# A change to a kernel

A Trainium2 kernel in Tile for eight cores. Each change is traced through the code before it is run; then its result is given, and at the end why.

## The inputs

From the reference program:

~~~python
kernel_name = 'mk_xattn_ffn_d1_seqx_r8_7290b5'
~~~

The reference program's inputs, by name, type and shape, before any split over the cores:

~~~text
x: bfloat16 [64, 64, 128]
ctx_1024: bfloat16 [64, 64, 128]
L0_xattn_ln_g: bfloat16 [128]
L0_xattn_ln_b: bfloat16 [128]
L0_xattn_cln_g: bfloat16 [128]
L0_xattn_cln_b: bfloat16 [128]
L0_xattn_Wq: bfloat16 [128, 1024]
L0_xattn_Wkv: bfloat16 [128, 128]
L0_xattn_Wo: bfloat16 [1024, 128]
L0_xattn_Wff1: bfloat16 [128, 1024]
L0_xattn_Wff2: bfloat16 [512, 128]
L0_ffn_ln1_g: bfloat16 [128]
L0_ffn_ln1_b: bfloat16 [128]
L0_ffn_ln2_g: bfloat16 [128]
L0_ffn_ln2_b: bfloat16 [128]
L0_ffn_wq: bfloat16 [128, 128]
L0_ffn_bq: bfloat16 [128]
L0_ffn_wk: bfloat16 [128, 128]
L0_ffn_bk: bfloat16 [128]
L0_ffn_wv: bfloat16 [128, 128]
L0_ffn_bv: bfloat16 [128]
L0_ffn_wo: bfloat16 [128, 128]
L0_ffn_bo: bfloat16 [128]
L0_ffn_gate_w: bfloat16 [128, 8]
L0_ffn_gate_b: bfloat16 [8]
L0_ffn_w1: bfloat16 [8, 128, 512]
L0_ffn_b1: bfloat16 [8, 512]
L0_ffn_w2: bfloat16 [8, 512, 128]
L0_ffn_b2: bfloat16 [8, 128]
~~~

## The kernel

This version passes the check below. Parts that the changes do not touch are left out, as marked.

~~~python
import numpy as np
from concourse import bass, mybir
F32 = mybir.dt.float32
BF16 = mybir.dt.bfloat16
ACTF = mybir.ActivationFunctionType
ALU = mybir.AluOpType
AX = mybir.AxisListType
EPS = 1e-5
ET = mybir.EngineType
MAN = {ET.PE, ET.Activation, ET.DVE, ET.Pool}
ENGS = (ET.PE, ET.Activation, ET.DVE, ET.Pool, ET.SP)
SH = ("core_a", "core_b", "hbm")
def _rearr(a, pat, sizes):
    def parse(t):
        groups, cur = [], None
        for tok in t.replace("(", " ( ").replace(")", " ) ").split():
            if tok == "(":
                cur = []
            elif tok == ")":
                groups.append(cur)
                cur = None
            elif cur is None:
# ... lines 23 to 41 left out
    for g in right:
# ... lines 43 to 45 left out
        out.append(n)
    return a.reshape(out)
class Buf:
    def __init__(self, make, shape, dtype, tag=None):
        self.make, self.real, self.shape, self.dtype, self.tag = make, None, shape, dtype, tag
        self.free = int(np.prod(shape[1:]))
        self.writer = np.full((4, self.free), -1, dtype=np.int32)
        self.readers = []
        self.users = set()
        if tag is None:
            self.real = make()
    def tile(self):
        if self.real is None:
            self.real = self.make()
        return self.real
    def __getitem__(self, key):
        idx = np.arange(self.free).reshape([1] + list(self.shape[1:]))
        return View(self, (), idx, 0, self.shape[0])[key]
class View:
    def __init__(self, buf, ops, idx, p0, p1):
        self.buf, self.ops, self.idx, self.p0, self.p1 = buf, ops, idx, p0, p1
    def __getitem__(self, key):
        k = key if isinstance(key, tuple) else (key,)
        f, p0, p1 = k[0], self.p0, self.p1
        if f.start is not None or f.stop is not None:
            p0, p1 = self.p0 + (f.start or 0), (self.p0 + f.stop if f.stop is not None else p1)
        return View(self.buf, self.ops + (("__getitem__", (key,), {}),), self.idx[(slice(None),) + k[1:]], p0, p1)
    def rearrange(self, pat, **kw):
        return View(self.buf, self.ops + (("rearrange", (pat,), kw),), _rearr(self.idx, pat, kw), self.p0, self.p1)
    def unsqueeze(self, d):
        return View(self.buf, self.ops + (("unsqueeze", (d,), {}),), np.expand_dims(self.idx, d), self.p0, self.p1)
    def broadcast_to(self, shape):
        return View(self.buf, self.ops + (("broadcast_to", (shape,), {}),),
                    np.broadcast_to(self.idx, [1] + list(shape[1:])), self.p0, self.p1)
    def ap(self):
        a = self.buf.tile()
        for name, args, kw in self.ops:
            a = getattr(a, name)(*args, **kw)
        return a
    def mask(self):
        m = np.zeros((4, self.buf.free), dtype=bool)
        m[self.p0 // 32:(self.p1 + 31) // 32, self.idx.reshape(-1)] = True
        return m
    def n(self):
        return int(np.prod(self.idx.shape))
def raw(x):
    return x.ap() if isinstance(x, View) else x
class Op:
    __slots__ = ("eng", "fn", "dur", "deps", "done", "mode", "bufs", "bias", "t0", "cols", "conc", "grp", "n")
class Recorder:
    LAT, SAME, phase = {"PE": 0.2, "ACT": 0.19, "DVE": 0.17, "Pool": 0.1}, {"PE": 0.0, "ACT": 0.1, "DVE": 0.12, "Pool": 0.1}, 8.6
    def __init__(self, slots):
        self.log, self.slots, self.ops, self.direct, self.bias, self.ndma, self.tdma = [], slots, [], True, 0.0, 0, 0.0
        self.issued, self.t0, self.cyc, self.grp = 0, 0.0, 0.0007, 0
    def note(self, op, reads, writes):
        i = len(self.ops)
        self.ops.append(op)
        op.t0, op.grp = self.t0, self.grp
        op.deps, op.bufs = set(), set()
        for v in reads:
            m, b = v.mask(), v.buf
            op.deps.update(int(w) for w in np.unique(b.writer[m]) if w >= 0)
            b.readers.append((i, m))
            op.bufs.add(b)
        for v in writes:
            m, b = v.mask(), v.buf
            op.deps.update(int(w) for w in np.unique(b.writer[m]) if w >= 0)
            keep = []
            for r, rm in b.readers:
                if r != i and (rm & m).any():
                    op.deps.add(r)
                    rm = rm & ~m
                    if not rm.any():
                        continue
                keep.append((r, rm))
            b.readers = keep
            b.writer[m] = i
            op.bufs.add(b)
        op.deps.discard(i)
        for b in op.bufs:
            b.users.add(i)
        return i
    def dma(self, eng, out, in_):
        nbytes = out.n() * (out.p1 - out.p0) * 2
        self.ndma += 1
        self.tdma = max(self.tdma, 1.9 + 0.36 * self.ndma) + nbytes / 345e3 + 0.02
        op = Op()
        op.eng, op.fn, op.dur, op.done, op.mode, op.bias = "DMA", None, 0.0, self.tdma, None, 0.0
        self.note(op, [], [out])
        eng.dma_start(out=out.ap(), in_=in_)
    def call(self, eng, dur, reads, fn):
        op = Op()
        op.eng, op.fn, op.dur, op.done, op.mode, op.bias = eng, fn, dur, None, None, self.bias
        self.note(op, reads, [])
    def add(self, eng, real, meth, args, kw):
        def fn():
            getattr(real, meth)(*[raw(a) for a in args], **{k: raw(v) for k, v in kw.items()})
        views = [v for v in list(args) + list(kw.values()) if isinstance(v, View)]
        out = kw["out"] if "out" in kw else args[0]
        reads = [v for v in views if v is not out]
        op = Op()
# ... lines 147 to 150 left out
        if eng == "PE":
            n = out.n()
            rhs = kw["rhs"] if "rhs" in kw else args[1]
            k, m = rhs.p1 - rhs.p0, out.p1 - out.p0
            op.conc = 1.0
            if 16 < k <= 32:
                op.conc, op.mode = 2.2, "q"
            elif m == 64 and n <= 512:
                op.conc, op.mode = 3.6, "h"
            op.cols = n * k / 128
            op.dur = max(self.cyc * 54, self.cyc * n) / op.conc
            op.n = n
        elif eng == "DVE":
            x = 1
            if bf and meth in ("tensor_scalar", "tensor_copy"):
                x = 2 if psum else 4
            elif bf and not psum and meth == "tensor_tensor":
                x = 2
            op.dur = n / 960.0 / x + 0.068 + 0.06 * (sum(isinstance(kw.get(a), View) for a in ("scalar1", "scalar2")))
            if meth == "reciprocal":
                op.dur = 0.065 + 0.00625 * n
        elif eng == "ACT":
            op.dur = n / 1200.0 + (0.052 if psum else 0.093) + 0.09 * (sum(isinstance(kw.get(a), View) for a in ("scale", "bias")))
        else:
            op.dur = 0.35 + 0.16 * n if kw.get("op") == ALU.pow else 0.12 + n * (2.1e-3 if meth == "tensor_tensor" else 0.95e-3)
        self.note(op, reads, [out])
        if self.direct:
            op.done = 0.0
            fn()
    def flush(self, t0=0.0, trials=400, limit=1.3):
        ops, first = self.ops, self.issued
        macro, of = [], {}
        lastpe = None
        for i in range(first, len(ops)):
            o = ops[i]
            if o.done is not None:
                continue
            if o.eng == "PE" and lastpe is not None:
                m = macro[lastpe]
                tgt = [b for b in o.bufs if b.tag is not None and i in b.users and any(u == m[-1] for u in b.users)]
                seen = set().union(*(ops[j].bufs for j in range(m[-1] + 1, i))) if m[-1] + 1 < i else set()
                if tgt and not (seen & set(tgt)) and sum(ops[j].dur for j in m) + o.dur < limit and ops[m[0]].mode == o.mode:
                    m.append(i)
                    of[i] = lastpe
                    continue
            macro.append([i])
# ... lines 197 to 201 left out
        succ = [set() for _ in range(n)]
        dur = [sum(ops[j].dur for j in m) for m in macro]
        ready0 = [t0] * n
        for a, m in enumerate(macro):
            for j in m:
                ready0[a] = max(ready0[a], ops[j].t0)
                for d in ops[j].deps:
                    if d in of:
                        if of[d] != a:
                            preds[a].add(of[d])
                            succ[of[d]].add(a)
                    elif ops[d].done is not None:
                        ready0[a] = max(ready0[a], ops[d].done)
        eng = [ops[m[0]].eng for m in macro]
        path = [0.0] * n
        for a in reversed(range(n)):
            path[a] = dur[a] + max([path[x] + (self.SAME if eng[x] == eng[a] else self.LAT)[eng[a]] for x in succ[a]], default=0.0)
        psum = [[b for b in {b for j in m for b in ops[j].bufs} if b.tag is not None] for m in macro]
        uses = {}
        for a in range(n):
            for b in psum[a]:
                uses[b] = uses.get(b, 0) + 1
        pe = [[(ops[j].n, ops[j].conc, ops[j].cols) for j in m] if eng[a] == "PE" else None for a, m in enumerate(macro)]
        modes = [ops[m[0]].mode or "f" for m in macro]
        grp = [ops[m[0]].grp for m in macro]
        info = (n, eng, dur, preds, succ, ready0, psum, uses, pe, modes, t0)
        rng = np.random.default_rng(3)
        best = None
        for trial in range(trials):
# ... lines 231 to 233 left out
            if trial:
                hold = {0: rng.uniform(0, 1), 1: 0.0, 2: rng.uniform(0, 1)}
                bias = {0: 0.0, 1: rng.uniform(0, 25), 2: rng.uniform(0, 14)}
                if best is not None and trial > trials // 2:
                    bias = {g: v + rng.normal(0, 1.0) for g, v in best[2].items()}
                    noise = best[3] + rng.normal(0, 0.4, n)
                    hold = {g: v * rng.uniform(0.8, 1.2) for g, v in best[4].items()}
                elif trial % 2:
                    noise = rng.normal(0, 1.0, n)
            prio = [path[a] + bias[grp[a]] + noise[a] for a in range(n)]
            res = self.place(info, prio, [hold[grp[a]] * dur[a] for a in range(n)])
            if res is None or (best is not None and res[0] > best[0] + 1.0):
                continue
# ... lines 247 to 257 left out
        self.issued = len(ops)
        return best[0]
    CASES = ((8.6, 3250, 1.0), (7.5, 3400, 1.05), (9.7, 3100, 1.1), (6.4, 3400, 1.0))
    def replay(self, info, order, after, phase, warm, factor):
        n, eng, dur, preds, succ, ready0, psum, uses, pe, modes, t0 = info
        lat = {e: v * factor for e, v in self.LAT.items()}
        same = self.SAME
        free = {"PE": t0, "ACT": t0, "DVE": t0, "Pool": t0}
        fin, cols, streak, mode, TICK = {}, {}, {}, "f", 3.413
        for _, a, _ in sorted(order):
            e = eng[a]
            st = max(free[e], ready0[a])
            for p in preds[a]:
                st = max(st, fin[p] + (same if eng[p] == e else lat)[e])
            for p in after.get(a, ()):
                st = max(st, fin[p] + lat[e])
            d = dur[a]
            if e == "PE":
                if modes[a] != mode:
# ... lines 277 to 279 left out
                if k not in streak:
                    streak[k] = streak.get(k - 1, 0) + 1 if cols.get(k - 1, 0.0) >= warm else 0
                r = 1 / 1200.0 if streak[k] == 0 else (1 / 2400.0 if streak[k] == 1 else 1 / 1950.0)
                d = 0.0
                for nn, cc, cw in pe[a]:
                    d += max(0.026, nn * r / cc)
                    kk = int((st + d + phase) / TICK)
                    cols[kk] = cols.get(kk, 0.0) + cw
            fin[a] = free[e] = st + d
        return max(fin.values())
    def place(self, info, prio, wait):
        n, eng, dur, preds, succ, ready0, psum, uses, pe, modes, t0 = info
        lat, same = self.LAT, self.SAME
        free = {"PE": t0, "ACT": t0, "DVE": t0, "Pool": t0}
        pool = {t: [(t0, -1)] * k for t, k in self.slots.items()}
        after = {}
        held, left = set(), dict(uses)
# ... lines 297 to 304 left out
        TICK = 3.413
        while len(order) < n:
            best = None
            for e, c in avail.items():
                f = free[e]
                pick = None
# ... lines 311 to 360 left out
            for x in succ[a]:
# ... lines 362 to 365 left out
                if npred[x] == 0:
                    avail[eng[x]].append(x)
        return end, order, after
class Eng:
    def __init__(self, rec, name, real):
        self._rec, self._name, self._real = rec, name, real
    def __getattr__(self, meth):
        return lambda *a, **k: self._rec.add(self._name, self._real, meth, a, k)
def input_shard_spec():
    return {"x": (SH, None, None), "ctx_1024": (SH, None, None)}
def kernel(tc, ins, outs):
    nc = tc.nc
    rec = Recorder({"mm": 8})
    V, S, G, T = Eng(rec, "DVE", nc.vector), Eng(rec, "ACT", nc.scalar), Eng(rec, "Pool", nc.gpsimd), Eng(rec, "PE", nc.tensor)
    out = outs[0]
    I = lambda n: ins["L0_" + n]
# ... lines 382 to 385 left out
    ):
        class cp:
            @staticmethod
            def tile(shape, dtype, name):
                return Buf(lambda: sb.tile(shape, dtype, name=name), shape, dtype)
        class rp:
            count = 0
            @staticmethod
            def tile(shape, dtype, name, tag=None, bufs=2):
                if rec.direct:
                    return Buf(lambda: rot.tile(shape, dtype, name=name, tag=tag or name, bufs=bufs), shape, dtype)
                rp.count += 1
                return cp.tile(shape, dtype, f"{name}_{rp.count}")
        wp = cp
        def ps(name, shape=(128, 512), dtype=F32, tag="mm", bufs=2):
            tag = "mm"
            return Buf(lambda: pp.tile(list(shape), dtype, name=name, tag=tag, bufs=rec.slots[tag]), shape, dtype, tag)
        ident = cp.tile([128, 128], BF16, name="ident")
        G.memset(ident[:], 1.0)
        G.affine_select(out=ident[:], in_=ident[:], pattern=[[-1, 128]], compare_op=ALU.is_equal,
                        fill=0.0, base=0, channel_multiplier=1)
        shift = cp.tile([128, 1], F32, name="shift")
        G.memset(shift[:], -32.0)
        onesc = cp.tile([128, 1], BF16, name="onesc")
        G.memset(onesc[:], 1.0)
        mhalf = cp.tile([128, 8], F32, name="mhalf")
        G.memset(mhalf[:], -0.5)
        xs = cp.tile([128, 4, 128], BF16, name="xs")
        cs = cp.tile([128, 4, 128], BF16, name="cs")
# ... lines 415 to 418 left out
        VA = ["xattn_ln_g", "xattn_ln_b", "xattn_cln_g", "xattn_cln_b"]
        VB = ["ffn_ln1_g", "ffn_ln1_b", "ffn_ln2_g", "ffn_ln2_b", "ffn_bq", "ffn_bk", "ffn_bv"]
        vra = cp.tile([4, 128], BF16, name="vra")
# ... lines 422 to 425 left out
        wkv = cp.tile([128, 128], BF16, name="wkv")
        rec.dma(nc.sync, wkv[:], I("xattn_Wkv")[:, :])
        wq1 = cp.tile([128, 1024], BF16, name="wq1")
        rec.dma(nc.sync, wq1[:], I("xattn_Wq")[:, :])
        wf1 = cp.tile([128, 1024], BF16, name="wf1")
        rec.dma(nc.sync, wf1[:], I("xattn_Wff1")[:, :])
        wo1 = cp.tile([128, 8, 128], BF16, name="wo1")
        rec.dma(nc.sync, wo1[:], I("xattn_Wo").rearrange("(c p) n -> p c n", p=128))
        wf2r = cp.tile([128, 4, 128], BF16, name="wf2r")
        rec.dma(nc.sync, wf2r[:], I("xattn_Wff2").rearrange("(p c) n -> p c n", c=4))
        wq2 = cp.tile([128, 128], BF16, name="wq2")
        wk2 = cp.tile([128, 128], BF16, name="wk2")
        wv2 = cp.tile([128, 128], BF16, name="wv2")
        wo2 = cp.tile([128, 128], BF16, name="wo2")
# ... lines 440 to 443 left out
        vrb = cp.tile([7, 128], BF16, name="vrb")
        for i, n in enumerate(VB):
            rec.dma(nc.sync, vrb[i:i + 1, :], I(n).rearrange("(o d) -> o d", o=1))
        bo_r = cp.tile([1, 128], BF16, name="bo_r")
        rec.dma(nc.sync, bo_r[:], I("ffn_bo").rearrange("(o d) -> o d", o=1))
        b1p = cp.tile([128, 512], BF16, name="b1p")
        b2p = cp.tile([128, 128], BF16, name="b2p")
        ohp = cp.tile([128, 512], BF16, name="ohp")
# ... lines 452 to 455 left out
        gb_r = cp.tile([1, 8], BF16, name="gb_r")
        rec.dma(nc.sync, gb_r[:], I("ffn_gate_b").rearrange("(o d) -> o d", o=1))
        gw = cp.tile([128, 8], BF16, name="gw")
        rec.dma(nc.sync, gw[:], I("ffn_gate_w")[:, :])
        w1 = cp.tile([128, 8, 512], BF16, name="w1")
        w2 = cp.tile([128, 8, 4, 128], BF16, name="w2")
        rec.dma(nc.sync, w1[:], I("ffn_w1").rearrange("e d f -> d e f"))
        rec.dma(nc.sync, w2[:], I("ffn_w2").rearrange("e (p c) h -> p e c h", c=4))
        ones1 = cp.tile([1, 128], BF16, name="ones1")
        V.memset(ones1[:], 1.0)
        v1bd = cp.tile([128, 4, 2, 65], BF16, name="v1bd")
        V.memset(v1bd[:], 0.0)
        for b2 in range(2):
            V.memset(v1bd[b2 * 64:(b2 + 1) * 64, :, b2, 64:65], 1.0)
        def vec_cols(rows, names, dst):
            vps = ps("vps", (128, 8), BF16)
            n = len(names)
            T.transpose(vps[:, 0:n], rows[:], ident[0:n, 0:n])
            V.tensor_copy(out=dst[:], in_=vps[:, 0:n])
            return {nm: dst[:, i:i + 1] for i, nm in enumerate(names)}
        def ln_stats(src, hf, name):
            st = rp.tile([128, 2, 6], F32, name="st_" + name, tag="lnst" + str(hf))
            mv = rp.tile([128, 2, 2], F32, name="mv_" + name, tag="lnmv" + str(hf))
            for k in range(2):
                V.bn_stats(out=st[:, k, :], in_=src[:, hf * 2 + k, :])
            for k in range(2):
                V.bn_aggr(out=mv[:, k, :], in_=st[:, k, :])
            return mv
        def rpow(items, hf, name):
            n = len(items)
            w = rp.tile([128, 2 * n], F32, name="w_" + name, tag=f"lnw{name}{hf}")
            r = rp.tile([128, 2 * n], F32, name="r_" + name, tag=f"lnr{name}{hf}")
            for i, (mv, a, b) in enumerate(items):
                V.tensor_scalar(out=w[:, 2 * i:2 * i + 2], in0=mv[:, :, 1], scalar1=a, scalar2=b, op0=ALU.mult, op1=ALU.add)
            G.tensor_tensor(out=r[:], in0=w[:], in1=mhalf[:, 0:2 * n], op=ALU.pow)
            return [r[:, 2 * i:2 * i + 2] for i in range(n)]
        def normalize(dst, src, hf, mv, r):
            for k in range(2):
                V.tensor_scalar(out=dst[:, hf * 2 + k, :], in0=src[:, hf * 2 + k, :], scalar1=mv[:, k, 0:1], scalar2=r[:, k:k + 1],
                                op0=ALU.subtract, op1=ALU.mult)
        def transpose2(src, hf, name):
            tp = ps("tp_" + name, (128, 2, 128), BF16)
            for k in range(2):
                T.transpose(tp[:, k, :], src[:, hf * 2 + k, :], ident[:])
            return tp[:].rearrange("p k t -> p (k t)")
        def hs(hf):
            return slice(hf * 256, hf * 256 + 256)
        zx = wp.tile([128, 4, 128], BF16, name="zx")
        zc = wp.tile([128, 4, 128], BF16, name="zc")
        xnT = wp.tile([128, 512], BF16, name="xnT")
        cnT = wp.tile([128, 512], BF16, name="cnT")
        vca = cp.tile([128, 4], F32, name="vca")
        wkk = cp.tile([128, 2, 64], BF16, name="wkk")
        col = {}
        def s_ln0(hf):
            mvx = ln_stats(xs, hf, "x")
            mvc = ln_stats(cs, hf, "c")
            rx, rc = rpow([(mvx, 1.0 + EPS, EPS * EPS), (mvc, 1.0, EPS)], hf, "x")
            yield
            if hf == 0:
                col.update(vec_cols(vra, VA, vca))
            normalize(zx, xs, hf, mvx, rx)
            normalize(zc, cs, hf, mvc, rc)
            tpx = transpose2(zx, hf, "x")
            V.tensor_scalar(out=xnT[:, hs(hf)], in0=tpx, scalar1=col["xattn_ln_g"],
                            scalar2=col["xattn_ln_b"], op0=ALU.mult, op1=ALU.add)
            tpc = transpose2(zc, hf, "c")
            S.activation(out=cnT[:, hs(hf)], in_=tpc, func=ACTF.Identity,
                         scale=col["xattn_cln_g"], bias=col["xattn_cln_b"])
            if hf == 0:
                V.tensor_copy(out=wkk[:], in_=wkv[:, 0:64].unsqueeze(1).broadcast_to([128, 2, 64]))
            yield
        KT = wp.tile([128, 512], BF16, name="KT")
        QT = wp.tile([128, 8, 512], BF16, name="QT")
        def s_qkv1(hf):
            kps = ps("kps", (128, 256))
            T.matmul(kps[:], lhsT=wkk[:].rearrange("p a d -> p (a d)"), rhs=cnT[:, hs(hf)], start=True, stop=True)
            S.activation(out=KT[:, hs(hf)], in_=kps[:], func=ACTF.Copy, scale=0.125)
            vp = ps("vp1", (128, 2, 64))
            for k in range(2):
# ... lines 536 to 541 left out
            for j in range(4):
                q = ps("qps", (128, 2, 256), tag="mm" if j % 2 else "st")
                for a in range(2):
                    hp = j * 2 + a
                    T.matmul(q[:, a, :], lhsT=wq1[:, hp * 128:(hp + 1) * 128], rhs=xnT[:, hs(hf)], start=True, stop=True)
                (V.tensor_copy if j == 3 else S.copy)(out=QT[:, j * 2:j * 2 + 2, hs(hf)], in_=q[:])
                yield 0.6
        OT = wp.tile([128, 4, 8, 128], BF16, name="OT")
        PT = wp.tile([128, 4, 2, 512], BF16, name="PT")
        def s_st1(p):
            for hh in range(2):
                h0 = hh * 64
                st = ps("st", tag="st", bufs=2)
                for b2 in range(2):
                    t0 = p * 128 + b2 * 64
                    T.matmul(st[b2 * 64:b2 * 64 + 64, :], lhsT=KT[h0:h0 + 64, t0:t0 + 64],
                             rhs=QT[h0:h0 + 64, :, t0:t0 + 64], start=True, stop=True)
                S.activation(out=PT[:, p, hh, :], in_=st[:], func=ACTF.Exp)
                yield 1.0
        def s_st1_safe(p):
            for hh in range(2):
# ... lines 563 to 569 left out
                mx = rp.tile([128, 8], F32, name="mx")
                V.tensor_reduce(out=mx[:], in_=st[:], axis=AX.X, op=ALU.max)
                sm = rp.tile([128, 8, 64], F32, name="sm")
                V.tensor_tensor(out=sm[:], in0=st[:], in1=mx[:].unsqueeze(2).broadcast_to([128, 8, 64]), op=ALU.subtract)
                pe = rp.tile([128, 8, 64], BF16, name="pe")
                S.activation(out=pe[:], in_=sm[:], func=ACTF.Exp)
# ... lines 576 to 582 left out
        rc1 = [wp.tile([128, 2, 2, 2, 4], F32, name=f"rc1_{h}") for h in range(2)]
        rc2 = [wp.tile([128, 2, 16], F32, name=f"rc2_{h}") for h in range(2)]
        def s_av1(p, q):
            On = rp.tile([128, 2, 2, 2, 64], BF16, name="On", bufs=4)
            Ons[p, q] = On
            rec = rc1[p // 2][:, p % 2, q]
            for h4 in range(2):
# ... lines 590 to 595 left out
                V.tensor_tensor(out=On[:, h4].rearrange("p b h d -> p (b h) d"), in0=ovv[:, :, 0:64],
                                in1=rec[:, h4].unsqueeze(2).broadcast_to([128, 4, 64]), op=ALU.mult)
            yield 0.9
        Ons = {}
        def s_tr1(p, q):
            On = Ons[p, q]
            tp = ps("tpo", (128, 2, 2, 2, 64), BF16)
            for j in range(4):
                T.transpose(tp[:, j // 2, :, j % 2, :], On[:, j // 2, j % 2].rearrange("p h d -> p (h d)"), ident[:])
            S.copy(out=OT[:, p, 4 * q:4 * q + 4].rearrange("p h t -> p (h t)"), in_=tp[:].rearrange("p a c b i -> p (a c b i)"))
            yield 0.5
        def s_attn1(p):
            yield from s_av1(p, 0)
            yield from s_av1(p, 1)
            yield from s_tr1(p, 0)
            yield from s_tr1(p, 1)
        uT = wp.tile([128, 4, 512], BF16, name="uT")
        wf1v = wf1[:].rearrange("p (a f c) -> p a c f", a=2, c=4)
        def s_ffn(hf, j):
            gp, hps = ps("gp", (128, 2, 256))[:, :], ps("hps", (128, 2, 256))[:, :]
            for a in range(2):
                T.matmul(gp[:, a, :], lhsT=wf1v[:, 1, 2 * j + a], rhs=xnT[:, hs(hf)], start=True, stop=True)
            for a in range(2):
                T.matmul(hps[:, a, :], lhsT=wf1v[:, 0, 2 * j + a], rhs=xnT[:, hs(hf)], start=True, stop=True)
            th = rp.tile([128, 2, 256], BF16, name="th")
            S.activation(out=th[:], in_=gp, func=ACTF.Tanh, scale=0.5)
            u1 = rp.tile([128, 2, 256], BF16, name="u1")
            V.scalar_tensor_tensor(out=u1[:], in0=th[:], scalar=1.0, in1=gp, op0=ALU.add, op1=ALU.mult)
            V.tensor_tensor(out=uT[:, 2 * j:2 * j + 2, hs(hf)], in0=u1[:], in1=hps, op=ALU.mult)
            yield 1.2
        x1 = wp.tile([128, 4, 128], F32, name="x1")
        def s_out1(hf):
            h2 = slice(hf * 2, hf * 2 + 2)
            xo = ps("xo", (128, 2, 128))
            for k in range(2):
                p = hf * 2 + k
                for c in range(4):
                    T.matmul(xo[:, k, :], lhsT=uT[:, c, p * 128:(p + 1) * 128], rhs=wf2[:, c, :], start=(c == 0), stop=False)
                for hp in range(8):
                    T.matmul(xo[:, k, :], lhsT=OT[:, p, hp, :], rhs=wo1[:, hp, :], start=False, stop=(hp == 7))
            V.tensor_tensor(out=x1[:, h2], in0=xo[:], in1=xs[:, h2], op=ALU.add)
            yield 1.2
        z1 = wp.tile([128, 4, 128], BF16, name="z1")
        xp = wp.tile([128, 4, 128], F32, name="xp")
        hnT = wp.tile([128, 512], BF16, name="hnT")
        def s_ln1(hf):
            h2 = slice(hf * 2, hf * 2 + 2)
            mv1 = ln_stats(x1, hf, "x1")
            yield 1.2
            (r2,) = rpow([(mv1, 1.0 + EPS, EPS * EPS)], hf, "x1")
            (r1,) = rpow([(mv1, 1.0, EPS)], hf, "x1b")
            normalize(z1, x1, hf, mv1, r2)
            yield 1.8
            tph = transpose2(z1, hf, "h")
            V.tensor_scalar(out=hnT[:, hs(hf)], in0=tph, scalar1=col["ffn_ln1_g"],
                            scalar2=col["ffn_ln1_b"], op0=ALU.mult, op1=ALU.add)
            normalize(xp, x1, hf, mv1, r1)
            G.tensor_tensor(out=xp[:, h2], in0=xp[:, h2], in1=cbc[:].unsqueeze(1).broadcast_to([128, 2, 128]), op=ALU.add)
            yield 1.0
        Qb = wp.tile([128, 512], BF16, name="Qb")
        Kb = wp.tile([128, 512], BF16, name="Kb")
        Qx = wp.tile([128, 4, 512], BF16, name="Qx")
        Kx = wp.tile([128, 4, 512], BF16, name="Kx")
        def s_qkv2(hf, safe=False):
            k2 = ps("k2", (128, 256))
            T.matmul(k2[:], lhsT=wk2[:], rhs=hnT[:, hs(hf)], start=True, stop=True)
            S.activation(out=Kb[:, hs(hf)], in_=k2[:], func=ACTF.Identity, bias=col["ffn_bk"])
            yield 0.6
            q2 = ps("q2", (128, 256))
            T.matmul(q2[:], lhsT=wq2[:], rhs=hnT[:, hs(hf)], start=True, stop=True)
            for m in range(4):
                if m < 2:
                    V.tensor_scalar(out=Qx[:, m, hs(hf)], in0=q2[:], scalar1=msk4s[:, m:m + 1], scalar2=bqm[:, m:m + 1], op0=ALU.mult, op1=ALU.add)
                else:
                    S.activation(out=Qx[:, m, hs(hf)], in_=q2[:], func=ACTF.Identity, scale=msk4s[:, m:m + 1], bias=bqm[:, m:m + 1])
            if safe:
                V.tensor_scalar(out=Qb[:, hs(hf)], in0=q2[:], scalar1=col["ffn_bq"], scalar2=8 ** -0.5, op0=ALU.add, op1=ALU.mult)
            yield 1.2
            v2 = ps("v2", (128, 2, 128))
            for k in range(2):
                t0 = hf * 256 + k * 128
                T.matmul(v2[:, k, :], lhsT=hnT[:, t0:t0 + 128], rhs=wv2[:], start=True, stop=True)
            for b2 in range(2):
                sl = slice(b2 * 64, b2 * 64 + 64)
                S.copy(out=v2bd[sl, hf * 2:hf * 2 + 2, :, b2, 0:16], in_=v2[sl, :, :].rearrange("p k (h c) -> p k h c", c=16))
            yield 0.5
        PT2 = wp.tile([128, 4, 2, 2, 4, 64], BF16, name="PT2")
        On2 = wp.tile([128, 4, 128], BF16, name="On2")
        OT2 = wp.tile([128, 4, 2, 64], BF16, name="OT2")
        def s_max2(hf):
            V.tensor_tensor(out=Kx[:, :, hs(hf)], in0=Kb[:, hs(hf)].unsqueeze(1).broadcast_to([128, 4, 256]), in1=mskx[:], op=ALU.mult)
            mmh = mm2[hf][:].rearrange("p (g a m) -> p g a m", g=4, m=4)
            for g in range(4):
# ... lines 689 to 699 left out
            D2 = rp.tile([128, 2, 4, 64], BF16, name="D2")
            V.tensor_tensor(out=D2[:], in0=mt[:].rearrange("p (b i) -> p b i", b=2).unsqueeze(2).broadcast_to([128, 2, 4, 64]),
                            in1=nd2[:].unsqueeze(1).broadcast_to([128, 2, 4, 64]), op=ALU.mult)
            D2s[hf] = D2
            yield 1.0
        D2s = {}
        def s_exp2(hf, safe=False):
# ... lines 707 to 723 left out
        x2 = wp.tile([128, 4, 128], F32, name="x2")
        res = wp.tile([128, 4, 128], F32, name="res")
        def s_av2(hf):
            h2 = slice(hf * 2, hf * 2 + 2)
            rec2 = rc2[hf]
            for pl in range(2):
# ... lines 730 to 736 left out
                for hh in range(2):
                    sl = slice(hh * 64, hh * 64 + 64)
                    V.tensor_tensor(out=On2[sl, p].rearrange("p (g d) -> p g d", d=8), in0=ov2[sl, :, hh * 8:hh * 8 + 8],
                                    in1=rec2[sl, pl].unsqueeze(2).broadcast_to([64, 16, 8]), op=ALU.mult)
            yield 1.6
            tp2 = ps("tp2", (128, 2, 128), BF16)
# ... lines 743 to 747 left out
            for k in range(2):
                for b2 in range(2):
                    for hh in range(2):
                        T.matmul(ao[b2 * 64:b2 * 64 + 64, k, :], lhsT=OT2[:, hf * 2 + k, hh, :], rhs=wo2z[:, b2, hh, :],
                                 start=(hh == 0), stop=(hh == 1))
            V.tensor_tensor(out=x2[:, h2], in0=ao[:], in1=xp[:, h2], op=ALU.add)
            G.tensor_tensor(out=res[:, h2], in0=x1[:, h2], in1=x2[:, h2], op=ALU.add)
            yield 0.8
        z2 = wp.tile([128, 4, 128], BF16, name="z2")
        h2T = wp.tile([128, 512], BF16, name="h2T")
        oh = wp.tile([128, 4, 8], F32, name="oh")
        ohb = wp.tile([128, 4, 4, 32], BF16, name="ohb")
        G.memset(ohb[:], 0.0)
        hm = wp.tile([128, 8, 512], BF16, name="hm")
        mid = wp.tile([128, 4, 512], BF16, name="mid")
        ob = [wp.tile([128, 128], BF16, name=f"ob{k}") for k in range(4)]
        w1v = w1[:].rearrange("p e (f c) -> p e c f", c=4)
        def s_gate(hf):
            h2 = slice(hf * 2, hf * 2 + 2)
            mv2 = ln_stats(x2, hf, "x2")
            yield 1.0
            (r3,) = rpow([(mv2, 1.0, EPS)], hf, "x2")
            normalize(z2, x2, hf, mv2, r3)
            yield 1.5
            tpz = transpose2(z2, hf, "z2")
            V.tensor_scalar(out=h2T[:, hs(hf)], in0=tpz, scalar1=col["ffn_ln2_g"],
                            scalar2=col["ffn_ln2_b"], op0=ALU.mult, op1=ALU.add)
            yield 1.0
            lps = ps("lps", (128, 2, 8))
            for k in range(2):
                t0 = hf * 256 + k * 128
                T.matmul(lps[:, k, :], lhsT=h2T[:, t0:t0 + 128], rhs=gw[:], start=True, stop=False)
                T.matmul(lps[:, k, :], lhsT=ones1[:], rhs=gb_r[:], start=False, stop=True)
            lmx = rp.tile([128, 2], F32, name="lmx")
            V.tensor_reduce(out=lmx[:], in_=lps[:], axis=AX.X, op=ALU.max)
            eq = rp.tile([128, 2, 8], F32, name="eq")
            V.tensor_tensor(out=eq[:], in0=lps[:], in1=lmx[:].unsqueeze(2).broadcast_to([128, 2, 8]), op=ALU.is_equal)
            V.tensor_tensor(out=eq[:], in0=eq[:], in1=iotaE[:].unsqueeze(1).broadcast_to([128, 2, 8]), op=ALU.mult)
            emx = rp.tile([128, 2], F32, name="emx")
            V.tensor_reduce(out=emx[:], in_=eq[:], axis=AX.X, op=ALU.max)
            for k in range(2):
                V.tensor_scalar(out=ohb[:, hf * 2 + k, :, 0:8], in0=eq[:, k, :].unsqueeze(1).broadcast_to([128, 4, 8]),
                                scalar1=emx[:, k:k + 1], scalar2=None, op0=ALU.is_equal)
            V.tensor_copy(out=oh[:, h2], in_=ohb[:, h2, 0, 0:8])
            yield 2.0
            otp = ps("otp", (128, 2, 128), BF16)
            for k in range(2):
                T.transpose(otp[:, k, :], ohb[:, hf * 2 + k].rearrange("p g e -> p (g e)"), ident[:])
            V.tensor_copy(out=ohp[:, hs(hf)], in_=otp[:].rearrange("p k t -> p (k t)"))
            yield 0.5
        def s_mask(hf):
            mks = [ps("mk", (128, 2, 256), tag="st", bufs=2) for _ in range(4)]
            for a in range(2):
                for g in range(4):
                    r = slice(g * 32, g * 32 + 32)
                    T.matmul(mks[g][:, a, :], lhsT=selE[r, 2 * g + a, :], rhs=ohp[r, hs(hf)],
                             start=True, stop=True, tile_position=(g * 32, 0))
            hb = h2T[:, hs(hf)].unsqueeze(1).broadcast_to([128, 2, 256])
            for j, mk in enumerate(mks):
                src = mk
                if j % 2:
                    src = rp.tile([128, 2, 256], BF16, name="mkb")
                    S.copy(out=src[:], in_=mk[:])
                V.tensor_tensor(out=hm[:, 2 * j:2 * j + 2, hs(hf)], in0=hb, in1=src[:], op=ALU.mult)
                yield 1.0
        def mp_mm(mp, hf, j):
            for a in range(2):
                c = 2 * j + a
                T.matmul(mp[:, a, :], lhsT=b1p[:].rearrange("p (f c) -> p c f", c=4)[:, c], rhs=ohp[:, hs(hf)], start=True, stop=False)
                for e in range(8):
                    T.matmul(mp[:, a, :], lhsT=w1v[:, e, c], rhs=hm[:, e, hs(hf)], start=False, stop=(e == 7))
        def s_moe1(hf):
            rec.cyc = 0.00045
            for j in range(2):
                mp = ps("mp", (128, 2, 256))[:, :]
                mp_mm(mp, hf, j)
                if j % 2 == 0:
                    S.activation(out=mid[:, 2 * j:2 * j + 2, hs(hf)], in_=mp, func=ACTF.Relu)
                else:
                    V.tensor_scalar(out=mid[:, 2 * j:2 * j + 2, hs(hf)], in0=mp, scalar1=0.0, scalar2=None, op0=ALU.max)
                yield 2.5
        dg = [cp.tile([128, 8, 128], BF16, name=f"dg{k}") for k in range(4)]
        def s_diag(k):
            G.tensor_tensor(out=dg[k][:], in0=ident[:].unsqueeze(1).broadcast_to([128, 8, 128]),
                            in1=oh[:, k, :].unsqueeze(2).broadcast_to([128, 8, 128]), op=ALU.mult)
            yield 0.1
        def yp_mm(yp, k, e0, n, c, m=128):
            T.matmul(yp, lhsT=mid[:, c, k * 128:(k + 1) * 128], rhs=w2[:, e0:e0 + n, c, :], start=(c == 0), stop=(c == 3))
        def yo_mm(yo, k, ym, e0, n):
            if e0 == 0:
                T.matmul(yo[:], lhsT=ohp[:, k * 128:(k + 1) * 128], rhs=b2p[:], start=True, stop=False)
            for e in range(e0, e0 + n):
                T.matmul(yo[:], lhsT=dg[k][:, e, :], rhs=ym[:, e, :], start=False, stop=(e == 7))
        def s_moe2(k):
            ym = rp.tile([128, 8, 128], BF16, name="ym")
# ... lines 843 to 852 left out
            yo_mm(yo, k, ym, 0, 8)
            V.tensor_tensor(out=ob[k][:], in0=yo[:], in1=res[:, k, :], op=ALU.add)
            yield 0.6
        def last_moe(send):
            mps = [ps("mp", (128, 2, 256))[:, :] for _ in range(2)]
            for j in range(2):
                mp_mm(mps[j], 1, j)
                if j == 0:
                    S.activation(out=mid[:, 0:2, hs(1)], in_=mps[0], func=ACTF.Relu)
                else:
                    V.tensor_scalar(out=mid[:, 2:4, hs(1)], in0=mps[1], scalar1=0.0, scalar2=None, op0=ALU.max)
            ym = [rp.tile([128, 8, 128], BF16, name="ym") for _ in range(2)]
            ya, yb, yc = [ps("yp", (128, 4, 128))[:, :] for _ in range(3)]
# ... lines 866 to 874 left out
            yo_mm(yo, 2, ym[0], 0, 8)
            V.tensor_tensor(out=ob[2][:], in0=yo[:], in1=res[:, 2, :], op=ALU.add)
            send(2)
            S.copy(out=ym[1][:, 0:4, :], in_=yc)
# ... lines 879 to 885 left out
            yo_mm(yo, 3, ym[1], 0, 8)
            V.tensor_tensor(out=ob[3][:], in0=yo[:], in1=res[:, 3, :], op=ALU.add)
            send(3)
        bvb = cbc = mm2 = msk4 = mskx = msk4s = bqm = nd2 = pmx = red4 = red8 = sel2 = v2bd = vcb = wf2 = wo2z = iotaE = selE = None
        every = [sb.tile([128, 8, 128], BF16, name=f"every{k}") for k in range(4)]
        ov = out.rearrange("(r k b) s d -> k (b s) r d", r=8, b=2)
        with tc.collective(replica_groups=[list(range(8))], shared_outs=[t[:] for t in every], sems=4) as cc:
            def send(k):
                cc.remote_dma_broadcast_einops(every[k][:], ob[k][:].ap(), remote_sem=cc.sems[k], repeat="R p f -> S p R f")
            def store(k):
                cc.wait_inc(cc.sems[k], 16, acquire=[every[k][:]])
                nc.sync.dma_start(out=ov[k], in_=every[k][:])
            def consts1():
                nonlocal bvb, cbc, msk4, msk4s, bqm, pmx, v2bd, vcb, wf2, wo2z
                rec.t0 = 6.8
                wf2 = cp.tile([128, 4, 128], BF16, name="wf2")
                G.tensor_scalar(out=wf2[:], in0=wf2r[:], scalar1=0.5, scalar2=0.0, op0=ALU.mult, op1=ALU.add)
                vcb = cp.tile([128, 7], F32, name="vcb")
                col.update(vec_cols(vrb, VB, vcb))
                v2bd = cp.tile([128, 4, 8, 2, 17], BF16, name="v2bd")
                G.memset(v2bd[:], 0.0)
                for b2 in range(2):
                    G.memset(v2bd[b2 * 64:(b2 + 1) * 64, :, :, b2, 16:17], 1.0)
                msk4 = cp.tile([128, 4], F32, name="msk4")
                V.tensor_reduce(out=msk4[:], in_=ident[:].rearrange("p (g m d) -> p m g d", g=4, m=4), axis=AX.XY, op=ALU.add)
                msk4s = cp.tile([128, 4], F32, name="msk4s")
                V.tensor_scalar(out=msk4s[:], in0=msk4[:], scalar1=8 ** -0.5, scalar2=None, op0=ALU.mult)
                bqm = cp.tile([128, 4], F32, name="bqm")
                V.tensor_scalar(out=bqm[:], in0=msk4s[:], scalar1=col["ffn_bq"], scalar2=None, op0=ALU.mult)
                pmx = cp.tile([128, 2, 2, 128], BF16, name="pmx")
                G.memset(pmx[:], 0.0)
                idv = ident[:].rearrange("p (a h d) -> p h a d", h=2, d=8)
                for b2 in range(2):
                    for hh in range(2):
                        G.tensor_copy(out=pmx[:, b2, hh].rearrange("p (a b d) -> p a b d", b=2, d=8)[:, :, b2, :], in_=idv[:, hh])
                wo2z = cp.tile([128, 2, 2, 128], BF16, name="wo2z")
                wps = ps("wps", (128, 2, 2, 128))
                for b2 in range(2):
                    for hh in range(2):
                        T.matmul(wps[:, b2, hh, :], lhsT=pmx[:, b2, hh, :], rhs=wo2[:], start=True, stop=True)
                S.copy(out=wo2z[:], in_=wps[:])
                bvb = cp.tile([128, 128], BF16, name="bvb")
                V.tensor_copy(out=bvb[:], in_=col["ffn_bv"].broadcast_to([128, 128]))
                cps = ps("cps", (128, 128))
                T.matmul(cps[:], lhsT=bvb[:], rhs=wo2[:], start=True, stop=False)
                T.matmul(cps[:], lhsT=ones1[:], rhs=bo_r[:], start=False, stop=True)
                cbc = cp.tile([128, 128], F32, name="cbc")
# ... lines 933 to 935 left out
            def consts2():
                nonlocal iotaE, selE
                rec.t0 = 6.8
                selE = cp.tile([128, 8, 128], BF16, name="selE")
                for g in range(4):
                    r = slice(g * 32, g * 32 + 32)
                    G.tensor_copy(out=selE[r], in_=ident[r, g * 32:g * 32 + 8].unsqueeze(2).broadcast_to([32, 8, 128]))
                iotaE = cp.tile([128, 8], F32, name="iotaE")
                for e in range(8):
                    G.memset(iotaE[:, e:e + 1], float(8 - e))
                rec.t0 = 0.0
                yield 0.2
            def consts_safe():
                nonlocal mskx, mm2, nd2, red4, red8, sel2
                mskx = cp.tile([128, 4, 256], BF16, name="mskx")
                G.tensor_scalar(out=mskx[:], in0=msk4[:].unsqueeze(2).broadcast_to([128, 4, 256]), scalar1=1.0, scalar2=0.0, op0=ALU.mult, op1=ALU.add)
                sel2 = cp.tile([128, 2, 64], BF16, name="sel2")
                nd2 = cp.tile([128, 4, 64], BF16, name="nd2")
                red8 = cp.tile([128, 8], F32, name="red8")
                V.tensor_reduce(out=red8[:], in_=ident[:].rearrange("p (g q m) -> p q g m", g=4, m=4), axis=AX.XY, op=ALU.add)
                V.tensor_copy(out=sel2[:], in_=red8[:, 0:2].unsqueeze(2).broadcast_to([128, 2, 64]))
                red4 = cp.tile([128, 4], F32, name="red4")
                V.tensor_reduce(out=red4[:], in_=ident[:].rearrange("p (q m) -> p m q", m=4), axis=AX.X, op=ALU.add)
                V.tensor_scalar(out=nd2[:], in0=red4[:].unsqueeze(2).broadcast_to([128, 4, 64]), scalar1=-1.0, scalar2=None, op0=ALU.mult)
                mm2 = [cp.tile([128, 128], BF16, name="mm2")]
                for t in mm2:
                    G.memset(t[:], 0.0)
            flag4 = wp.tile([128, 4], F32, name="flag4")
            def check(hf):
                rs = (rc1[hf][:].rearrange("p a b c d -> p (a b c d)"), rc2[hf][:].rearrange("p a b -> p (a b)"))
                for n, r in enumerate(rs):
                    lo = rp.tile([128, 32], F32, name="lo")
                    V.tensor_scalar(out=lo[:], in0=r, scalar1=1e25, scalar2=None, op0=ALU.is_le)
                    f = flag4[:, 2 * hf + n:2 * hf + n + 1]
                    V.scalar_tensor_tensor(out=lo[:], in0=r, scalar=1e-30, in1=lo[:], op0=ALU.is_ge, op1=ALU.mult)
                    V.tensor_reduce(out=f, in_=lo[:], axis=AX.X, op=ALU.min)
            def flag_value():
                fb = wp.tile([128, 1], BF16, name="fb")
                V.tensor_reduce(out=fb[:], in_=flag4[:], axis=AX.X, op=ALU.min)
                fp = ps("fp", (1, 1))
                T.matmul(fp[:], lhsT=fb[:], rhs=onesc[:], start=True, stop=True)
                fi = wp.tile([1, 1], mybir.dt.int32, name="fi")
                V.tensor_copy(out=fi[:], in_=fp[:])
                return fi
            def chain(hf):
                a, b = 2 * hf, 2 * hf + 1
                for _ in s_ln0(hf):
                    pass
                for g in (s_ffn(hf, 0), s_qkv1(hf), s_ffn(hf, 1), s_st1(a), s_st1(b), s_av1(a, 0), s_av1(a, 1), s_tr1(a, 0), s_av1(b, 0),
                          s_tr1(a, 1), consts1() if hf == 0 else (), s_av1(b, 1), s_tr1(b, 0), s_tr1(b, 1),
                          s_out1(hf), s_ln1(hf), s_qkv2(hf), consts2() if hf == 0 else (), s_exp2(hf), s_av2(hf), s_gate(hf), s_mask(hf), s_diag(a), s_diag(b)):
                    yield from g
                check(hf)
            def moe(hf):
                for g in (s_moe1(hf), s_moe2(2 * hf), s_moe2(2 * hf + 1)):
                    yield from g
            def run(*gens):
                for g in gens:
                    for _ in g:
                        pass
# ... lines 996 to 1008 left out
            with tc.If(bad, preferred_fallthrough_block=False) as branch:
                def rotate(t, split, **kw):
                    v = t[:].rearrange("p " + split, **kw)
                    a, b, n = v.idx.shape[1], v.idx.shape[3], v.idx.shape[2]
                    tmp = rp.tile([128, a, n, b], t.dtype, name="rot" + str(t.dtype), tag=f"rot{t.dtype}{a * n * b}", bufs=1)
                    V.tensor_copy(out=tmp[:, :], in_=v)
                    V.tensor_copy(out=v[:, :, 0:n - 1], in_=tmp[:, :, 1:n])
                    V.tensor_copy(out=v[:, :, n - 1:n], in_=tmp[:, :, 0:1])
# ... lines 1017 to 1046 left out
~~~

## The check

Each version is built for the chip and then run in the instruction-level simulator with its race detector on. The run must end, and the outputs must be finite and agree with the reference within bounds. A version can fail by a data race, a semaphore race, a deadlock, NaN or inf, wrong values, a read of memory that it has not written, or a refusal by the build. The simulator fills memory that was never written with NaN and refuses most reads of bytes that still belong to an earlier tile. Tile gives a tile its slot at its first write; tiles of one tag take their slots in the order in which the code first writes them, while other ready work may be reordered; a deadlock over slots is found when the kernel is built.

## Change 1, to the kernel above

~~~diff
--- before.py
+++ after.py
@@ -172,7 +172,7 @@
         elif eng == "ACT":
             op.dur = n / 1200.0 + (0.052 if psum else 0.093) + 0.09 * (sum(isinstance(kw.get(a), View) for a in ("scale", "bias")))
         else:
-            op.dur = 0.35 + 0.16 * n if kw.get("op") == ALU.pow else 0.12 + n * (2.1e-3 if meth == "tensor_tensor" else 0.95e-3)
+            op.dur = 0.35 + 0.16 * n if ALU.pow in (kw.get("op"), kw.get("op1")) else 0.12 + n * (2.1e-3 if meth == "tensor_tensor" else 0.95e-3)
         self.note(op, reads, [out])
         if self.direct:
             op.done = 0.0
@@ -483,6 +483,10 @@
             return mv
         def rpow(items, hf, name):
             n = len(items)
+            if n == 1:
+                r = rp.tile([128, 2], F32, name="r_" + name, tag=f"lnr{name}{hf}")
+                G.tensor_scalar(out=r[:], in0=items[0][0][:, :, 1], scalar1=items[0][2] / items[0][1], scalar2=-0.5, op0=ALU.add, op1=ALU.pow)
+                return [r[:, 0:2]]
             w = rp.tile([128, 2 * n], F32, name="w_" + name, tag=f"lnw{name}{hf}")
             r = rp.tile([128, 2 * n], F32, name="r_" + name, tag=f"lnr{name}{hf}")
             for i, (mv, a, b) in enumerate(items):
@@ -638,6 +642,7 @@
         z1 = wp.tile([128, 4, 128], BF16, name="z1")
         xp = wp.tile([128, 4, 128], F32, name="xp")
         hnT = wp.tile([128, 512], BF16, name="hnT")
+        g1s = cp.tile([128, 1], F32, name="g1s")
         def s_ln1(hf):
             h2 = slice(hf * 2, hf * 2 + 2)
             mv1 = ln_stats(x1, hf, "x1")
@@ -647,7 +652,7 @@
             normalize(z1, x1, hf, mv1, r2)
             yield 1.8
             tph = transpose2(z1, hf, "h")
-            V.tensor_scalar(out=hnT[:, hs(hf)], in0=tph, scalar1=col["ffn_ln1_g"],
+            V.tensor_scalar(out=hnT[:, hs(hf)], in0=tph, scalar1=g1s[:, 0:1],
                             scalar2=col["ffn_ln1_b"], op0=ALU.mult, op1=ALU.add)
             normalize(xp, x1, hf, mv1, r1)
             G.tensor_tensor(out=xp[:, h2], in0=xp[:, h2], in1=cbc[:].unsqueeze(1).broadcast_to([128, 2, 128]), op=ALU.add)
@@ -781,8 +786,8 @@
             lmx = rp.tile([128, 2], F32, name="lmx")
             V.tensor_reduce(out=lmx[:], in_=lps[:], axis=AX.X, op=ALU.max)
             eq = rp.tile([128, 2, 8], F32, name="eq")
-            V.tensor_tensor(out=eq[:], in0=lps[:], in1=lmx[:].unsqueeze(2).broadcast_to([128, 2, 8]), op=ALU.is_equal)
-            V.tensor_tensor(out=eq[:], in0=eq[:], in1=iotaE[:].unsqueeze(1).broadcast_to([128, 2, 8]), op=ALU.mult)
+            for k in range(2):
+                V.scalar_tensor_tensor(out=eq[:, k, :], in0=lps[:, k, :], scalar=lmx[:, k:k + 1], in1=iotaE[:], op0=ALU.is_equal, op1=ALU.mult)
             emx = rp.tile([128, 2], F32, name="emx")
             V.tensor_reduce(out=emx[:], in_=eq[:], axis=AX.X, op=ALU.max)
             for k in range(2):
@@ -906,6 +911,7 @@
                 G.memset(v2bd[:], 0.0)
                 for b2 in range(2):
                     G.memset(v2bd[b2 * 64:(b2 + 1) * 64, :, :, b2, 16:17], 1.0)
+                V.tensor_scalar(out=g1s[:], in0=col["ffn_ln1_g"], scalar1=(1.0 + EPS) ** -0.5, scalar2=None, op0=ALU.mult)
                 msk4 = cp.tile([128, 4], F32, name="msk4")
                 V.tensor_reduce(out=msk4[:], in_=ident[:].rearrange("p (g m d) -> p m g d", g=4, m=4), axis=AX.XY, op=ALU.add)
                 msk4s = cp.tile([128, 4], F32, name="msk4s")
~~~

### Trace

1. The diff, in order.
 - `add`: the Pool duration estimate now treats `op1=ALU.pow` as pow.
 - `rpow`: a one-item call takes a new path. One Pool `tensor_scalar` goes from `mv[:, :, 1]` to `r` [128,2] F32, tag `lnr{name}{hf}`. The `w` tile and its DVE op go away.
 - Before `s_ln1`: new tile `g1s` [128,1] F32, untagged.
 - `s_ln1`: the `hnT` scale reads `g1s[:, 0:1]` in place of `col["ffn_ln1_g"]`.
 - `s_gate`: two DVE ops over [128,2,8] become two `scalar_tensor_tensor` ops over [128,8].
 - `consts1`: a DVE op writes `g1s`.
 - No semaphore or PSUM tag is altered.

2. Duration hunk. Does the membership test break other Pool calls? `memset` and `affine_select` give `(None, None)`, and `G.tensor_scalar` for `wf2` gives `(None, ALU.add)`; both are false for pow. The tensor-tensor pow still matches through `op`. The value only feeds `op.dur`, which orders scheduling; dependencies come from `note`, which does not read durations. With n = 2 the estimate is 0.35 + 0.32 = 0.67. The placement loop is partly left out, so its exact order cannot be traced. What is printed carries `preds` and PSUM slots through it, and the list of PSUM users is unchanged except for one more DVE reader of `lps`.

3. Which calls enter the new `rpow` path? `s_ln0` passes two items, so it keeps the old path. `s_ln1` calls it with `(mv1, 1.0 + EPS, EPS * EPS)` and `(mv1, 1.0, EPS)`; `s_gate` calls it with `(mv2, 1.0, EPS)`.

4. Values of that path. The old form was (a·var + b)^-0.5, equal to a^-0.5 · (var + b/a)^-0.5. The new form gives only the second factor.
 - For `r1` and `r3`, a = 1, b/a = 1e-5, so the result is identical.
 - For `r2`, a = 1.00001 and b/a is about 1e-10; the factor (1.00001)^-0.5 is missing from `r2`. Is it restored? `r2` feeds only `normalize(z1, ...)`, and `z1` is read by `transpose2(z1, hf, "h")`, whose result goes to `hnT` times the scale. The scale is now `g1s`, written as `col["ffn_ln1_g"]` times `(1.0 + EPS) ** -0.5`. The product is restored exactly up to rounding, and the bias is added after the scale, so it is untouched. `xp` uses `r1`, which needs no factor.

5. Shapes and legality of the Pool op. `mv` is [128,2,2]; `mv[:, :, 1]` is [128,2] with a step of two elements, matching `r[:]`. Both are SBUF F32, so the rule that GpSimd has no PSUM access (Trainium skill, GPSIMD Engine Reference) is not met with a violation. Scalars are Python floats. Pool already runs `tensor_scalar` with two scalars for `wf2` and `ALU.pow` in `tensor_tensor`; the combination of the two is new. The Trainium skill does not say whether that pair is accepted, so a residual build risk remains. A zero variance gives (1e-10)^-0.5 = 1e5, finite.

6. Ordering of that op. In `s_ln1` of half 0, its neighbours on Pool include earlier constants and the later `xp` add. `add` collects views, so `in0` is a read of `mv`, written by `bn_aggr` for k = 0 and k = 1; `note` adds both writers. `normalize` then reads `r[:, k:k + 1]`, k = 0 and 1, and depends on the Pool op. These are cross-engine edges on tiles, which Tile turns into waits. The removed `w` had only the pow as its reader, so no other wait went with it.

7. Do tags collide? `lnrx0` and `lnrx1` from `s_ln0`; `lnrx10`, `lnrx11`, `lnrx1b0`, `lnrx1b1`, `lnrx20`, `lnrx21` from the rest. All are distinct, and each one-item tag has shape [128,2] as before. In recorded mode each tile gets its own name through `rp.count`. In direct mode `r2` and `r1` of one half are different tags, so the live pair does not share a slot.

8. `g1s` order. It is created before `s_ln1` is defined, with tag `None`, so the real tile is made at once. Its writer stands after `col.update(vec_cols(vrb, VB, vcb))`, so the key `ffn_ln1_g` exists and `vcb` is written. In `chain(0)`, `consts1()` comes before `s_ln1(hf)`. For half 1 the interleaving is in the omitted lines; can its `s_ln1` be recorded before `consts1`? The same stage evaluates `cbc[:]`, and `cbc` is `None` until later in that same `consts1`; such an order would stop in Python in the printed kernel already. `g1s` is written earlier in the function than `cbc` is created, so it is closed. A use inside the fallback branch reads the tile written before the branch. `consts1` does not assign the name, so no `nonlocal` is needed.

9. `g1s` operands. `in0` is a [128,1] F32 SBUF slice, `scalar1` a float, `scalar2=None`, the form already used for `msk4s`. As a pointer scalar beside `col["ffn_ln1_b"]`, both are F32, so the shared-dtype rule for two pointer scalars (Trainium skill, VectorE: DVE Perf Modes) holds.

10. The gate. Trip k = 0: `in0=lps[:, 0, :]` [128,8] in PSUM, `scalar=lmx[:, 0:1]`, `in1=iotaE[:]` [128,8] in SBUF, out `eq[:, 0, :]`. Trip k = 1 is the same with index 1. The result is (lps == lmx) · iotaE, exactly the old pair. Could the comparison lose equality? `lmx` is the F32 maximum of the same F32 values, so it matches. Only one tensor input is in PSUM, and only one tensor input is in SBUF, so the quadrant pair hazard does not arise; all operands start at partition 0. `add` gathers every `View` in `kw`, so `lmx` and `iotaE` become reads; `iotaE` has its eight memsets in `consts2`, ahead of `s_gate`. Both trips together write all 16 columns of `eq` before `emx` reduces it, and the in-place multiply is gone.

11. Space: `g1s` adds 4 bytes per partition before padding, while `w` tiles disappear for six calls, so growth is nil.

12. Weighing. No fault was met. The riskiest new access is the scale read of `g1s`, closed by its write in `consts1` ahead of `cbc`. The remaining doubt is acceptance of `op1=ALU.pow` in a Pool `tensor_scalar`. The forecast is that the version passes.

Verdict before the run: it passes the check (chance of passing: 88 in 100).

### Result

The version was refused by the build.

~~~text
AssertionError: tensor_scalar on nc.gpsimd: op0=add and op1=pow must each be one of bypass, add, subtract, mult, max, min, is_equal, is_gt, is_ge, is_le, is_lt, the Pool engine's TENSOR_SCALAR op set (neuron-cc: NCC_IXCG966 "Instruction engine check failed (Pool)"; a bit-vector op pair is a Vector-engine-only form there, NCC_IBIR766). not_equal and the bit-vector ops run on nc.vector.tensor_scalar; divide, pow, mod and abs_max on neither engine's tensor_scalar
~~~

## Why change 1 failed

Another version passed the same check. Against the failing version:

~~~diff
--- before.py
+++ after.py
@@ -484,8 +484,10 @@
         def rpow(items, hf, name):
             n = len(items)
             if n == 1:
+                w = rp.tile([128, 2], F32, name="w_" + name, tag=f"lnw{name}{hf}")
                 r = rp.tile([128, 2], F32, name="r_" + name, tag=f"lnr{name}{hf}")
-                G.tensor_scalar(out=r[:], in0=items[0][0][:, :, 1], scalar1=items[0][2] / items[0][1], scalar2=-0.5, op0=ALU.add, op1=ALU.pow)
+                G.tensor_scalar(out=w[:], in0=items[0][0][:, :, 1], scalar1=items[0][2] / items[0][1], scalar2=0.0, op0=ALU.add, op1=ALU.add)
+                G.tensor_tensor(out=r[:], in0=w[:], in1=mhalf[:, 0:2], op=ALU.pow)
                 return [r[:, 0:2]]
             w = rp.tile([128, 2 * n], F32, name="w_" + name, tag=f"lnw{name}{hf}")
             r = rp.tile([128, 2 * n], F32, name="r_" + name, tag=f"lnr{name}{hf}")
~~~

The build stops on the set of ops that an instruction accepts, not on a scheduling or data question. In `rpow`, the new branch `if n == 1:` issues `G.tensor_scalar(out=r[:], in0=items[0][0][:, :, 1], ..., op0=ALU.add, op1=ALU.pow)`. `G` is `Eng(rec, "Pool", nc.gpsimd)`, so `getattr(real, meth)` calls `nc.gpsimd.tensor_scalar`.

The deciding rule comes from the message: both ops of a Pool `tensor_scalar` must be in a list of eleven (bypass, add, subtract, mult, max, min and five comparisons). `add` is in it and `pow` is not; the message adds that pow is on neither engine's `tensor_scalar`. One-item calls come from `s_ln1` (twice) and `s_gate`; the message names none of them, and any one suffices.

The passing code already used pow on Pool, but through `G.tensor_tensor(out=r[:], in0=w[:], in1=mhalf[:, 0:2 * n], op=ALU.pow)`, a different instruction.

The repair brings back `w`, writes it with `op0=ALU.add, op1=ALU.add` (second scalar 0.0), and takes the power with `G.tensor_tensor(out=r[:], in0=w[:], in1=mhalf[:, 0:2], op=ALU.pow)`. `mhalf` holds -0.5, so the arithmetic is the same. This cures the fault: the illegal instruction is gone.

On a chip. The build refuses this version, so no program exists and nothing reaches a chip.

The trace in hindsight. Step 5 went wrong. It reached the right line and wrote that the pair of `tensor_scalar` and `ALU.pow` "is new", then left it as "a residual build risk"; step 12 repeated that doubt and still forecast a pass. The assumption was that an op legal in one Pool instruction and two scalars legal in another combine. The printed code hinted otherwise: pow appears only as `op=ALU.pow` in `tensor_tensor`, fed by the specially built tile `mhalf` of -0.5 and by a separate `V.tensor_scalar` with mult and add. That detour suggests the scalar form was unavailable, though the list itself is known from the message.

Step 11 stands: `w` disappears "for six calls", three one-item calls over two halves, and six such tiles outweigh the one small tile `g1s`, which is padded as they are. The factor arithmetic in step 4, the `g1s` order and the gate rewrite stand; the version that passed keeps them.

To carry over. When a change folds a power into a Pool `tensor_scalar`, check each of `op0` and `op1` against that instruction's own op set. Acceptance of `ALU.pow` in Pool `tensor_tensor` does not carry over to it.
